# A change to a kernel

A Trainium2 kernel in raw Bass. Each change is traced through the code before it is run; then its result is given, and at the end why.

## The inputs

From the reference program:

~~~python
kernel_name = 'mk_conv_preact_d1_conv_nchw384_r2_6287c4'
_drawn_inputs = setup_inputs
def setup_inputs(seed: int=0):
    np.random.seed(seed)
    _w = jnp.asarray
    def _rec_inputs():
        import jax
        import jax.numpy as jnp
        _gk = jax.random.key(seed)
        x = -0.0001538 + 1 * jax.random.normal(jax.random.fold_in(_gk, 1), (16, 192, 32, 32), jnp.float32)
        return x
    x = _rec_inputs()
    def _L0_conv_setup():
        import jax, jax.numpy as jnp
        import numpy as np
        DIM = 192
        DIM_HEAD = 32
        NUM_HEAD = DIM // DIM_HEAD
        SCALE = DIM_HEAD ** (-0.5)
        key = jax.random.key(seed)
        k1, k2, k3, k4 = jax.random.split(key, 4)
        x = jax.random.normal(k1, (16, DIM, 32, 32), dtype=jnp.float32)
        qkv_w = jax.random.normal(k2, (3 * DIM, DIM), dtype=jnp.float32) * DIM ** (-0.5)
        proj_w = jax.random.normal(k3, (DIM, DIM), dtype=jnp.float32) * DIM ** (-0.5)
        proj_b = jax.random.normal(k4, (DIM,), dtype=jnp.float32) * 0.01
        return {'x': x, 'qkv_w': qkv_w, 'proj_w': proj_w, 'proj_b': proj_b}
    _L0_conv_all = _L0_conv_setup()
    _L0_conv_in = {k: v for k, v in _L0_conv_all.items() if k in ('qkv_w', 'proj_w', 'proj_b')}
    del _L0_conv_all
    return {'x': x, 'L0_conv_qkv_w': _L0_conv_in['qkv_w'], 'L0_conv_proj_w': _L0_conv_in['proj_w'], 'L0_conv_proj_b': _L0_conv_in['proj_b']}
def setup_inputs(seed=0):
    import zlib
    import numpy as np
    out = dict(_drawn_inputs(seed))
    spreads = {}
    factors = {'L0_conv_proj_b': 6.007}
    for name, (base, spread) in spreads.items():
        noise = np.random.default_rng([zlib.crc32(name.encode()), seed]).standard_normal(out[name].shape)
        drawn = base * np.exp(spread * noise) if base else spread * noise
        out[name] = jnp.asarray(drawn.astype(out[name].dtype))
    for name, factor in factors.items():
        out[name] = (out[name] * factor).astype(out[name].dtype)
    return out
~~~

## The kernel

This version passes the check below. Parts that the changes do not touch are left out, as marked.

~~~python
from contextlib import ExitStack
from math import sqrt
import numpy as np
import concourse.bass as bass
from concourse import mybir
F32 = mybir.dt.float32
F16 = mybir.dt.float16
ALU = mybir.AluOpType
ACT = mybir.ActivationFunctionType
AX_X = mybir.AxisListType.X
BATCH = 16
C = 192
H = W = 32
N = H * W
HEADS = 6
D = C // HEADS
GROUPS = 32
GROUP = C // GROUPS
EPS = 1e-5
SCALE = D ** -0.5
P = 128
HALF = 512
HALVES = N // HALF
TILES = N // P
PAIRS = HEADS // 2
SLOTS = PAIRS * TILES
CB = C - P
SCORE_UNITS = 4
SCORE_BANKS = 3
MAX_BANKS = 3
MAX_UNITS = SCORE_UNITS * SLOTS // MAX_BANKS
RING = 4
PAIR_RING = 4
STACK = 3 * D
SHIFTED = STACK + 2
SHIFT = 2.0 ** 15
LIMIT = 8192.0
XHAT_MAX = sqrt(GROUP * N)
PROJ_LIMIT = 64.0
LEAD = 12
SHIFT_SLOTS = {5: 1, 13: 2, 21: 0}
STATS_AT = ((8, 1), (9, 1), (10, 1), (11, 1))
STATS_OUT_SLOT, STATS_IN_SLOT = 18, 20
AGGREGATE_AT = (22, 2)
RSTD_SLOT = 23
NORM_OUT_SLOT, NORM_IN_SLOT = 0, 1
XHAT_AT = ((3, 3), (4, 1), (5, 3), (6, 1), (6, 3), (7, 3), (9, 1), (9, 3))
XLO_SLOTS = (8, 10)
QK_FIRST_SLOTS = (12, 13, 14, 15, 16, 17)
QK_SECOND_SLOTS = (19, 21, 22)
V_SECOND_SLOTS = (10, 13, 14, 15)
SHIFT_FIRST_SLOTS = {20: 0}
SHIFT_LAST_SLOTS = {4: 1, 12: 2}
XHAT_SECOND_AT = ((16, 1), (16, 3), (17, 1), (17, 3), (18, 1), (18, 3), (19, 1), (19, 3))
XLO_SECOND_SLOTS = (18, 20)
RSTD_SECOND_SLOT = 11
STACK_FIRST_SLOTS = {16: 0, 18: 1, 20: 2}
NORM_SECOND_SLOTS = (17, 19)
LOAD_SECOND_SLOT = 23
V_SLOTS = (7, 8, 9, 11)
QK_SLOTS = (12, 15, 19)
QK_LATE_SLOTS = (3, 4, 6)
PROJ_SLOTS = (17, 20, 22)
SUMS_SLOTS = {10: 0, 18: 1, 2: 2}
EXTRA_SLOTS = (*SHIFT_SLOTS, *V_SLOTS, *QK_SLOTS, *QK_LATE_SLOTS, *PROJ_SLOTS, *SUMS_SLOTS)
assert len(set(EXTRA_SLOTS)) == len(EXTRA_SLOTS)
STACK_SLOTS = {7: 0, 9: 1, 11: 2}
QK_READERS = ((0, 1), (0, 2), (1, 2))
LOAD_SLOT = 10
PAIR = 2
PAIRS_A_HEAD = TILES // PAIR
BIAS_AT = ((10, 1), (11, 3))
QUAD_AT = 1
ADDED = (2, 4, 8, 10)
READY = (2, 6, 8, 10)
HEADS_TAKEN = TILES
SUMS_SPREAD = TILES + 4
INVERTED = TILES + 5
INV_SPREAD = TILES + 6
INV_GATHERED = TILES + 7
DIVIDED = TILES + 10
MOVED = (23, 22, 22)
VALUES_UNIT, HEADS_UNIT = 2, 3
SHIFT_UNIT = 3
STATS = 4
GROUP_STEPS = 3
XHAT = 8
LO = 2
MOVE = 16
ATTN_MOVES = 4
LAST = PAIRS * BATCH - 1
BLOCKS = 3
Y_MOVES = 3
STACK_MOVES = 6
# ... lines 95 to 97 left out
        self.parity = at % 2
# ... lines 99 to 102 left out
        self.first, self.second = at == -2, at == -1
# ... lines 104 to 127 left out
    def maxed(self, s):
        if s < SLOTS - LEAD:
            return (self.b, self.parity, s + LEAD) if self.attend else None
        return (self.b + 1, 1 - self.parity, s + LEAD - SLOTS) if self.follow else None
# ... lines 132 to 135 left out
    def made(self, i):
        return (self.b + 2, self.parity) if i < len(self.qk_slots) else (self.b + 1, 1 - self.parity)
    def ordinal(self, slot):
        return self.extras + sum(self.extra(s) is not None for s in range(slot))
    def due(self, s, offset, every):
        at = s - offset
        if at % every == 0 and at >= 0 and self.attend:
            return [(self.b, self.parity, at // every)]
        if at % every == 0 and -SLOTS <= at < 0 and self.tail and not (self.closing and at == -every):
            return [(self.b - 1, 1 - self.parity, (at + SLOTS) // every)]
        return []
    def moved(self, s):
        return [x for p in range(PAIRS) for x in self.due(s, MOVED[p], TILES) if x[2] == p]
SPREAD = 4 * HALF // P
SETUP = 19
def run_steps(step):
    extras = 0
    for at in range(-3, BATCH + 1):
        st = Step(at, at, extras)
        step(st)
        extras = st.ordinal(SLOTS)
    return extras
def due(count):
    return count > 0
def group_norm_attention(nc, x, qkv_wT, proj_wT, proj_b, identity, out):
    with ExitStack() as ctx:
        def sb(name, shape, dt):
            return ctx.enter_context(nc.sbuf_tensor(name, shape, dt))
        def psum(name, shape):
            return ctx.enter_context(nc.psum_tensor(name, shape, F32))
        def sem(name):
            return ctx.enter_context(nc.semaphore(name))
        scores_ps = psum("scores_ps", [P, SCORE_BANKS, HALF])
        max_ps = psum("max_ps", [P, MAX_BANKS, HALF])
        extra_ps = psum("extra_ps", [P, HALF])
        heads_ps = psum("heads_ps", [P, HALF])
        q_stack = sb("q_stack", [P, 2, HEADS, N], F16)
        k_stack = sb("k_stack", [P, 2, HEADS, N], F16)
        v_sb = sb("v_sb", [P, 2, TILES, C], F32)
        probs = sb("probs", [P, 2, RING, N], F32)
        prob_pairs = sb("prob_pairs", [P, 2, PAIR_RING, N], F32)
# ... lines 177 to 181 left out
        qk_hi = sb("qk_hi", [P, 3, N], F16)
        qk_lo = sb("qk_lo", [P, 3, N], F16)
# ... lines 184 to 187 left out
        inv_rows = nc.dram_tensor("inv_rows", (4, HALF), F32, kind="Internal").ap()
# ... lines 189 to 193 left out
        attn_a_lo = sb("attn_a_lo", [P, N], F16)
        attn_b = sb("attn_b", [P, N], F16)
        x_res = sb("x_res", [P, BLOCKS, HALF], F32)
        w_f32 = prob_pairs[:, 0, 0:2, 0:3 * C]
        wp_f32 = prob_pairs[:, 0, 2:4, 0:C]
        w_abs = prob_pairs[:, 1, 0:2, 0:3 * C]
        wp_abs = prob_pairs[:, 1, 2:4, 0:C]
        w_hi = sb("w_hi", [P, 2, 3 * C], F16)
        w_lo = sb("w_lo", [P, 2, 3 * C], F16)
        wp_hi = sb("wp_hi", [P, 2, C], F16)
        wp_lo = sb("wp_lo", [P, 2, C], F16)
        bias = sb("bias", [P, 2], F32)
        ident = sb("ident", [P, P], F32)
        ones = sb("ones", [P, P], F32)
        l1_max = sb("l1_max", [P, 4], F32)
        unscale = sb("unscale", [P, 4], F32)
        rescale = sb("rescale", [P, 4], F32)
        proj_unscale = sb("proj_unscale", [P, 1], F32)
        exp_scale = sb("exp_scale", [P, 1], F32)
        half_stats = sb("half_stats", [P, 2, HALVES, 6], F32)
        stats_rows = nc.dram_tensor("stats_rows", (C, 6 * HALVES), F32, kind="Internal").ap()
        group_stats = sb("group_stats", [GROUPS, GROUP * 6 * HALVES], F32)
        group_mv = sb("group_mv", [GROUPS, 2], F32)
        var_eps = sb("var_eps", [GROUPS, 1], F32)
        neg_mu = sb("neg_mu", [GROUPS, 1], F32)
        minus_half = sb("minus_half", [GROUPS, 1], F32)
        group_norm = sb("group_norm", [GROUPS, 2], F32)
        norm_rows = nc.dram_tensor("norm_rows", (C, 2), F32, kind="Internal").ap()
        chan_norm = sb("chan_norm", [P, 2, 2, 2], F32)
        half_max = sb("half_max", [P, 2, TILES, HALVES], F32)
        neg_max = sb("neg_max", [P, 2 * TILES], F32)
        shift_rows = sb("shift_rows", [2 * TILES, 2, P], F16)
        const_loaded = sem("const_loaded")
        setup = sem("setup")
        l1_ready = sem("l1_ready")
        shift_set = sem("shift_set")
        x_loaded = [sem(f"x_loaded{i}") for i in range(2)]
        stats_step = sem("stats_step")
        stats_out = sem("stats_out")
        stats_in = sem("stats_in")
        stats_seen = sem("stats_seen")
        group_step = sem("group_step")
        rstd_step = sem("rstd_step")
        norm_out = sem("norm_out")
        norm_in = sem("norm_in")
# ... lines 239 to 267 left out
        def qk_bank(st, i):
            if not st.first or i == 0:
                return extra_ps[:, :]
            return heads_ps[:, :] if i == 1 else (scores_ps[:, i - 2, :] if i < 5 else max_ps[:, 0, :])
# ... lines 272 to 278 left out
        def _(sp):
            def load_x(j):
                sp.dma_start(x_sb[:, j % 2, 0, :], x[j, 0:P, :]).then_inc(x_loaded[j % 2], MOVE)
                for r in range(2):
                    sp.dma_start(x_sb[CB * r:CB * (r + 1), j % 2, 1, :], x[j, P:C, :]).then_inc(x_loaded[j % 2], MOVE)
            load_x(0)
            sp.dma_start(w_f32[:, 0, :], qkv_wT[0:P, :]).then_inc(const_loaded, MOVE)
            for r in range(2):
                sp.dma_start(w_f32[CB * r:CB * (r + 1), 1, :], qkv_wT[P:C, :]).then_inc(const_loaded, MOVE)
            sp.dma_start(wp_f32[:, 0, :], proj_wT[0:P, :]).then_inc(const_loaded, MOVE)
            for r in range(2):
                sp.dma_start(wp_f32[CB * r:CB * (r + 1), 1, :], proj_wT[P:C, :]).then_inc(const_loaded, MOVE)
            sp.dma_start(bias[:, :], proj_b).then_inc(const_loaded, MOVE)
            sp.dma_start(ident[:, :], identity).then_inc(const_loaded, MOVE)
            load_x(1)
            def write_stats(j):
                sp.wait_ge(stats_step, STATS * (j + 1))
                if due(j):
                    sp.wait_ge(stats_in, MOVE * j)
                for t, rows in enumerate((P, CB)):
                    sp.dma_start(stats_rows[P * t:P * t + rows, :],
                                 half_stats[0:rows, t, :, :].rearrange("p a b -> p (a b)")
                                 ).then_inc(stats_out, MOVE)
            def read_stats(j):
                sp.wait_ge(stats_out, 2 * MOVE * (j + 1))
                if due(j):
                    sp.wait_ge(group_step, GROUP_STEPS * j)
                sp.dma_start(group_stats[:, :],
                             stats_rows[:, :].rearrange("(g c) k -> g (c k)", c=GROUP)
                             ).then_inc(stats_in, MOVE)
            def write_norm(j):
                sp.wait_ge(rstd_step, 2 * (j + 1))
                if due(j):
                    sp.wait_ge(norm_in, 3 * MOVE * j)
                sp.dma_start(norm_rows[:, :].rearrange("(g c) k -> g c k", c=GROUP),
                             group_norm[:, :].unsqueeze(1).broadcast_to([GROUPS, GROUP, 2])
                             ).then_inc(norm_out, MOVE)
            def read_norm(j):
                sp.wait_ge(norm_out, MOVE * (j + 1))
                if due(j - 1):
                    sp.wait_ge(xhat_ready, XHAT * (j - 1))
                sp.dma_start(chan_norm[:, j % 2, 0, :], norm_rows[0:P, :]).then_inc(norm_in, MOVE)
                for r in range(2):
                    sp.dma_start(chan_norm[CB * r:CB * (r + 1), j % 2, 1, :],
                                 norm_rows[P:C, :]).then_inc(norm_in, MOVE)
            write_stats(0)
            read_stats(0)
            write_norm(0)
            write_stats(1)
            read_norm(0)
            read_stats(1)
            def stack_pair(par, p):
                for stack, row, parts in ((q_stack, 2 * D * p, (qk_hi, qk_lo, qk_hi)),
                                          (k_stack, C + 2 * D * p, (qk_hi, qk_hi, qk_lo))):
                    for n, part in enumerate(parts):
                        sp.dma_start(stack[D * n:D * (n + 1), par, 2 * p:2 * p + 2, :],
                                     part[row % P:row % P + 2 * D, row // P, :]).then_inc(stacked[p], MOVE)
            def step(st):
                b = st.b
                for s in range(SLOTS):
# ... lines 339 to 345 left out
                        read_stats(b + 3)
                    if st.first and s in STACK_FIRST_SLOTS:
                        sp.wait_ge(extra_freed, st.ordinal(s))
                        stack_pair(st.parity, STACK_FIRST_SLOTS[s])
                    if st.first and s == NORM_SECOND_SLOTS[0]:
                        write_norm(1)
                    if st.first and s == NORM_SECOND_SLOTS[1]:
                        read_norm(1)
                    if s in STACK_SLOTS and st.late:
                        sp.wait_ge(extra_freed, st.ordinal(QK_LATE_SLOTS[-1]) + 1)
# ... lines 356 to 407 left out
            for half in range(HALVES):
                sp.dma_start(out[BATCH - 1, P:C, HALF * half:HALF * (half + 1)],
                             x_res[CB * half:CB * (half + 1), 2, :]).then_inc(y_stored, MOVE)
            sp.wait_ge(y_stored, MOVE * (Y_MOVES * (BATCH - 1) + 2 * HALVES))
        @block.tensor
        def _(pe):
            pe.wait_ge(setup, 5)
            for i in range(4):
                ps = extra_ps[:, 0:C] if i == 3 else (scores_ps[:, i, 0:C] if i < 2 else max_ps[:, 0, 0:C])
                w = (wp_abs[:, :, :] if i == 3 else w_abs[:, :, C * i:C * (i + 1)])
                pe.matmul(ps, ones[:, :], w[:, 0, :], start=True, stop=False)
                last = pe.matmul(ps, ones[0:CB, :], w[0:CB, 1, :], start=False, stop=True)
            last.then_inc(l1_ready, 1)
            def in_groups(to, weights, moving, start, stop):
                for at in range(0, weights.shape[-1], D):
                    last = pe.matmul(to[at:at + D, :], weights[:, at:at + D], moving, start=start, stop=stop)
                return last
# ... lines 425 to 444 left out
            def fill(st, s, part):
# ... lines 446 to 450 left out
                if kind == "shift" and part == 0:
                    pe.wait_ge(neg_max_ready, PAIRS * st.shifted(i)[0] + i + 1)
                    last = pe.transpose(extra_ps[0:2 * TILES, 0:P], neg_max[:, :], ident[:, :])
                elif kind == "qk":
                    t, half = divmod(i, 2)
                    j, par = st.made(i)
                    if i == 0 and part == 0:
                        pe.wait_ge(xlo_ready, LO * (j + 1))
                    o, n = slice(P * t, P * (t + 1)), slice(HALF * half, HALF * (half + 1))
                    last = product(part, qk_bank(st, i), w_hi[:, :, o], w_lo[:, :, o], xhat_a_hi[:, par, n],
                                   xhat_a_lo[:, par, n], xhat_b[:, par, n])
                elif kind == "v":
                    par, o = 1 - st.parity, slice(2 * C, 3 * C)
                    n = slice(P * (2 * i + part), P * (2 * i + part + 1))
                    to = extra_ps[:, C * part:C * (part + 1)]
                    in_groups(to, xhat_a_hi[:, par, n], w_hi[:, 0, o], True, False)
# ... lines 467 to 513 left out
            def weigh(b, par, s):
# ... lines 515 to 518 left out
                for half in range(HALVES):
                    for a in range(2):
                        at, h = D * (2 * half + a), 2 * p + a
                        last = pe.matmul(heads_ps[at:at + D, :],
                                         v_sb[:, par, tile, D * h:D * (h + 1)],
                                         probs[:, a, s % RING, HALF * half:HALF * (half + 1)],
                                         start=(tile == 0), stop=(tile == TILES - 1))
                last.then_inc(heads_done, 1)
            pe.wait_ge(setup, SETUP)
            pe.wait_ge(shift_set, 1)
            def step(st):
                for s in range(SLOTS):
                    for u in range(SCORE_UNITS):
                        if st.attend:
                            score(st, s, u)
                        if u == VALUES_UNIT:
                            if s == 0 and st.tail:
                                weigh(st.b - 1, 1 - st.parity, SLOTS - 1)
                            elif s > 0 and st.attend:
                                weigh(st.b, st.parity, s - 1)
                        if u == 2 and st.extra(s) is not None and st.extra(s)[0] == "shift":
                            fill(st, s, 0)
                        if st.maxed(s) is not None:
                            row_max(st, s, u)
                        if u >= 2 and st.extra(s) is not None and st.extra(s)[0] != "shift":
                            fill(st, s, u - 2)
# ... lines 545 to 571 left out
        def _(act):
# ... lines 573 to 598 left out
            def split_heads(st, s):
                for j, par, p in st.due(s, DIVIDED + 1, TILES):
                    k = PAIRS * j + p
                    act.wait_ge(divided, k + 1)
                    if due(k):
                        act.wait_ge(attn_moved, MOVE * ATTN_MOVES * k)
                    nc.scalar.copy(heads_hi[:, :], heads_out[:, :]).then_inc(heads_hi_ready, 1)
            def normalise(st, k):
                t, hi, half = k // 4, k // 2 % 2, k % 2
                if k == 0:
                    act.wait_ge(norm_in, 3 * MOVE * (st.b + 3))
                    if due(st.b + 2):
                        act.wait_ge(xlo_ready, LO * (st.b + 2))
                n = slice(HALF * half, HALF * (half + 1))
                to = (xhat[:, t, n], (xhat_a_hi, xhat_b)[t][:, st.parity, n])[hi]
# ... lines 614 to 631 left out
            def step(st):
                for s in range(SLOTS):
                    take(st, s)
                    if st.attend:
                        for u in range(SCORE_UNITS):
                            a, half = divmod(u, 2)
                            g = SCORE_UNITS * (SLOTS * st.b + s) + u
                            if u == 0 and due(SLOTS * st.b + s - RING + 1):
                                act.wait_ge(heads_done, SLOTS * st.b + s - RING + 1)
                                was, q = divmod((s - RING) // PAIR, PAIRS_A_HEAD)
                                act.wait_ge(pairs_added, ADDED[-1] * (PAIRS * st.b + was) + ADDED[q])
                            act.wait_ge(scores_ready, g + 1)
                            nc.scalar.activation(probs[:, a, s % RING, HALF * half:HALF * (half + 1)],
                                                 scores_ps[:, u_bank(s, u), :], ACT.Exp,
                                                 scale=exp_scale[:, 0:1]).then_inc(probs_ready, 1)
                            between(st, s, u)
                    else:
                        for u in range(SCORE_UNITS):
                            between(st, s, u)
# ... lines 651 to 655 left out
        def _(pool):
            nc.gpsimd.memset(k_stack[STACK:SHIFTED, :, :, :], SHIFT).then_inc(shift_set, 1)
            def scale_rows(j):
                pool.wait_ge(group_step, GROUP_STEPS * (j + 1))
                if due(j):
                    pool.wait_ge(norm_out, MOVE * j)
                nc.gpsimd.tensor_tensor(group_norm[:, 0:1], var_eps[:, :], minus_half[:, :],
                                        ALU.pow).then_inc(rstd_step, 1)
                pool.wait_ge(rstd_step, 2 * j + 1)
                nc.gpsimd.tensor_tensor(group_norm[:, 1:2], neg_mu[:, :], group_norm[:, 0:1],
                                        ALU.mult).then_inc(rstd_step, 1)
            def step(st):
                for s in range(SLOTS):
# ... lines 669 to 695 left out
                    if st.attend and s % PAIR == 1 and not (k == LAST and q > QUAD_AT):
# ... lines 697 to 703 left out
                        if q == QUAD_AT:
                            for a in range(2):
                                pool.wait_ge(pairs_added, ADDED[-1] * k + ADDED[q] + a - 1)
                                nc.gpsimd.tensor_tensor(prob_pairs[:, a, q, :], prob_pairs[:, a, q, :],
                                                        prob_pairs[:, a, q - 1, :],
                                                        ALU.add).then_inc(pairs_added, 1)
                    if st.first and s == RSTD_SECOND_SLOT:
                        scale_rows(1)
                    if st.take_stats and s == RSTD_SLOT:
                        scale_rows(st.b + 3)
            scale_rows(0)
            run_steps(step)
        @block.vector
        def _(dve):
            def half_statistics(j, n):
                t, half = divmod(n, 2)
                if n == 0:
                    dve.wait_ge(x_loaded[j % 2], MOVE * 3 * (j // 2 + 1))
                    if due(j):
                        dve.wait_ge(stats_out, 2 * MOVE * j)
                nc.vector.bn_stats(half_stats[:, t, half, :],
                                   x_sb[:, j % 2, t, HALF * half:HALF * (half + 1)]).then_inc(stats_step, 1)
            def statistics(j):
                dve.wait_ge(stats_in, MOVE * (j + 1))
                if due(j):
                    dve.wait_ge(rstd_step, 2 * j)
                dve.sem_inc(stats_seen, 1)
                nc.vector.bn_aggr(group_mv[:, :], group_stats[:, :]).then_inc(group_step, 1)
                dve.wait_ge(group_step, GROUP_STEPS * j + 1)
                nc.vector.tensor_scalar(var_eps[:, :], group_mv[:, 1:2], EPS, None,
                                        ALU.add).then_inc(group_step, 1)
                nc.vector.tensor_scalar(neg_mu[:, :], group_mv[:, 0:1], -1.0, None,
                                        ALU.mult).then_inc(group_step, 1)
            nc.vector.memset(minus_half[:, :], -0.5)
            nc.vector.memset(ones[:, :], 1.0).then_inc(setup, 1)
            for n in range(2 * HALVES):
                half_statistics(0, n)
            dve.wait_ge(const_loaded, MOVE * 8)
            for t in range(2):
                for w, absolute in ((w_f32, w_abs), (wp_f32, wp_abs)):
                    nc.vector.scalar_tensor_tensor(out=absolute[:, t, :], in0=w[:, t, :], scalar=-1.0,
                                                   in1=w[:, t, :], op0=ALU.mult,
                                                   op1=ALU.max).then_inc(setup, 1)
            statistics(0)
            for n in range(2 * HALVES):
                half_statistics(1, n)
            dve.wait_ge(l1_ready, 1)
            nc.vector.tensor_reduce(l1_max[:, 0:2], scores_ps[:, 0:2, 0:C], AX_X, ALU.max).then_inc(setup, 1)
            nc.vector.tensor_reduce(l1_max[:, 2:3], max_ps[:, 0, 0:C], AX_X, ALU.max).then_inc(setup, 1)
            nc.vector.tensor_reduce(l1_max[:, 3:4], extra_ps[:, 0:C], AX_X, ALU.max).then_inc(setup, 1)
            dve.wait_ge(setup, 8)
            nc.vector.tensor_scalar(unscale[:, 0:3], l1_max[:, 0:3], XHAT_MAX / LIMIT, 1e-30,
                                    ALU.mult, ALU.max).then_inc(setup, 1)
            nc.vector.tensor_scalar(unscale[:, 3:4], l1_max[:, 3:4], 1.0 / PROJ_LIMIT, 1e-30,
                                    ALU.mult, ALU.max).then_inc(setup, 1)
            dve.wait_ge(setup, 10)
            nc.vector.reciprocal(rescale[:, :], unscale[:, :]).then_inc(setup, 1)
            nc.vector.tensor_scalar(exp_scale[:, :], unscale[:, 0:1], unscale[:, 1:2], SCALE,
                                    ALU.mult, ALU.mult)
            nc.vector.tensor_scalar(proj_unscale[:, :], unscale[:, 2:3], unscale[:, 3:4], None, ALU.mult)
            dve.wait_ge(setup, 11)
            for i in range(3):
                sec = slice(C * i, C * (i + 1))
                nc.vector.tensor_scalar(w_f32[:, :, sec], w_f32[:, :, sec], rescale[:, i:i + 1], None,
                                        ALU.mult).then_inc(setup, 1)
            nc.vector.tensor_scalar(wp_f32[:, :, :], wp_f32[:, :, :], rescale[:, 3:4], None,
                                    ALU.mult).then_inc(setup, 1)
            dve.wait_ge(setup, 15)
            nc.vector.tensor_copy(w_hi[:, :, :], w_f32[:, :, :]).then_inc(setup, 1)
            nc.vector.tensor_copy(wp_hi[:, :, :], wp_f32[:, :, :]).then_inc(setup, 1)
            dve.wait_ge(setup, 17)
            nc.vector.tensor_tensor(w_lo[:, :, :], w_f32[:, :, :], w_hi[:, :, :], ALU.subtract).then_inc(setup, 1)
            nc.vector.tensor_tensor(wp_lo[:, :, :], wp_f32[:, :, :], wp_hi[:, :, :],
                                    ALU.subtract).then_inc(setup, 1)
            statistics(1)
            def row_max(st, s, u):
                j, par, s = st.maxed(s)
                p, tile = divmod(s, TILES)
# ... lines 782 to 819 left out
            def step(st):
                for s in range(SLOTS):
                    for u in range(SCORE_UNITS):
                        if u == 0 and s > 0 and st.extra(s - 1) is not None and st.extra(s - 1)[0] != "shift":
                            read(st, s - 1)
                        if u == SHIFT_UNIT and st.extra(s) is not None and st.extra(s)[0] == "shift":
                            read(st, s)
                        if st.take_stats and (s, u) in STATS_AT:
                            half_statistics(st.b + 3, STATS_AT.index((s, u)))
                        if st.take_stats and (s, u) == AGGREGATE_AT:
                            statistics(st.b + 3)
                        if st.maxed(s) is not None:
                            row_max(st, s, u)
                    for j, par, p in st.due(s, INVERTED, TILES):
                        k = PAIRS * j + p
                        dve.wait_ge(sums_spread_out, MOVE * (k + 1))
                        if due(k):
                            dve.wait_ge(inv_gathered, MOVE * k)
                        nc.vector.reciprocal(inv_spread[:, :], sums_spread[:, :]).then_inc(inverted, 1)
                    if st.maxed(s) is not None and st.maxed(s)[2] % TILES == TILES - 1:
                        j, par, at = st.maxed(s)
                        for bank in range(MAX_BANKS):
                            dve.wait_ge(max_read[bank], MAX_UNITS * j
                                        + (SCORE_UNITS * (at + 1) - bank + MAX_BANKS - 1) // MAX_BANKS)
                        nc.vector.tensor_reduce(neg_max[:, :],
                                                half_max[:, :, :, :].rearrange("p a t h -> p (a t) h"),
                                                AX_X, ALU.max, negate=True).then_inc(neg_max_ready, 1)
# ... lines 847 to 864 left out
def u_bank(s, u):
    return (SCORE_UNITS * s + u) % SCORE_BANKS
def kernel(x, L0_conv_qkv_w, L0_conv_proj_w, L0_conv_proj_b):
    import concourse.bacc as bacc
    from concourse.bass_utils import run_bass_kernel_spmd
    paired = np.arange(C).reshape(PAIRS, 2, D).transpose(0, 2, 1).reshape(C)
    order = np.concatenate([paired, C + paired, np.arange(2 * C, 3 * C)])
    arrays = {
        "x": np.ascontiguousarray(x).reshape(BATCH, C, N),
        "qkv_wT": np.ascontiguousarray(np.asarray(L0_conv_qkv_w).T[:, order]),
        "proj_wT": np.ascontiguousarray(np.asarray(L0_conv_proj_w).T),
        "proj_b": np.ascontiguousarray(np.stack([np.asarray(L0_conv_proj_b)[0:P],
                                                np.tile(np.asarray(L0_conv_proj_b)[P:C], 2)], axis=1)),
        "identity": np.eye(P, dtype=np.float32),
    }
    nc = bacc.Bacc("TRN2", target_bir_lowering=False, num_devices=1)
    ins = [nc.dram_tensor(name, a.shape, mybir.dt.from_np(a.dtype), kind="ExternalInput").ap()
           for name, a in arrays.items()]
    out = nc.dram_tensor("out", (BATCH, C, N), F32, kind="ExternalOutput").ap()
# ... lines 884 to 887 left out
~~~

## The check

Each version is built for the chip and then run in the instruction-level simulator with its race detector on. The run must end, and the outputs must be finite and agree with the reference within bounds. A version can fail by a data race, a semaphore race, a deadlock, NaN or inf, wrong values, a read of memory that it has not written, or a refusal by the build. The simulator fills memory that was never written with NaN and refuses most reads of bytes that still belong to an earlier tile.

## Change 1, to the kernel above

~~~diff
--- before.py
+++ after.py
@@ -53,9 +53,11 @@
 SHIFT_LAST_SLOTS = {4: 1, 12: 2}
 XHAT_SECOND_AT = ((16, 1), (16, 3), (17, 1), (17, 3), (18, 1), (18, 3), (19, 1), (19, 3))
 XLO_SECOND_SLOTS = (18, 20)
-RSTD_SECOND_SLOT = 11
-STACK_FIRST_SLOTS = {16: 0, 18: 1, 20: 2}
-NORM_SECOND_SLOTS = (17, 19)
+RSTD_SECOND_SLOT = 2
+STACK_FIRST_SLOTS = {14: (0, (0,)), 16: (0, (1,)), 18: (1,), 20: (2,)}
+STATS_SECOND_SLOT = 17
+AGGREGATE_SECOND_SLOT = 1
+NORM_SECOND_SLOTS = (2, 4)
 LOAD_SECOND_SLOT = 23
 V_SLOTS = (7, 8, 9, 11)
 QK_SLOTS = (12, 15, 19)
@@ -147,7 +149,7 @@
     def moved(self, s):
         return [x for p in range(PAIRS) for x in self.due(s, MOVED[p], TILES) if x[2] == p]
 SPREAD = 4 * HALF // P
-SETUP = 19
+FIRST_AGGREGATED, FIRST_SPREAD = 2, 5
 def run_steps(step):
     extras = 0
     for at in range(-3, BATCH + 1):
@@ -157,7 +159,7 @@
     return extras
 def due(count):
     return count > 0
-def group_norm_attention(nc, x, qkv_wT, proj_wT, proj_b, identity, out):
+def group_norm_attention(nc, x, qkv_wT, proj_wT, proj_b, group_mean, identity, out):
     with ExitStack() as ctx:
         def sb(name, shape, dt):
             return ctx.enter_context(nc.sbuf_tensor(name, shape, dt))
@@ -194,10 +196,10 @@
         attn_a_lo = sb("attn_a_lo", [P, N], F16)
         attn_b = sb("attn_b", [P, N], F16)
         x_res = sb("x_res", [P, BLOCKS, HALF], F32)
-        w_f32 = prob_pairs[:, 0, 0:2, 0:3 * C]
-        wp_f32 = prob_pairs[:, 0, 2:4, 0:C]
-        w_abs = prob_pairs[:, 1, 0:2, 0:3 * C]
-        wp_abs = prob_pairs[:, 1, 2:4, 0:C]
+        w_f32 = prob_pairs[:, 0, 0:2, 0:4 * C]
+        w_abs = prob_pairs[:, 1, 0, 0:4 * C]
+        w_sum = prob_pairs[:, 1, 1, 0:4 * C]
+        means = probs[:, 0, 0:2, 0:2 * P]
         w_hi = sb("w_hi", [P, 2, 3 * C], F16)
         w_lo = sb("w_lo", [P, 2, 3 * C], F16)
         wp_hi = sb("wp_hi", [P, 2, C], F16)
@@ -216,16 +218,27 @@
         group_mv = sb("group_mv", [GROUPS, 2], F32)
         var_eps = sb("var_eps", [GROUPS, 1], F32)
         neg_mu = sb("neg_mu", [GROUPS, 1], F32)
-        minus_half = sb("minus_half", [GROUPS, 1], F32)
+        minus_half = sb("minus_half", [P, 2], F32)
+        first_stats = sb("first_stats", [P, 2, 2], F32)
+        first_offset = sb("first_offset", [P, 2], F32)
+        first_square = sb("first_square", [P, 2], F32)
+        first_var = sb("first_var", [P, 2], F32)
         group_norm = sb("group_norm", [GROUPS, 2], F32)
         norm_rows = nc.dram_tensor("norm_rows", (C, 2), F32, kind="Internal").ap()
         chan_norm = sb("chan_norm", [P, 2, 2, 2], F32)
         half_max = sb("half_max", [P, 2, TILES, HALVES], F32)
         neg_max = sb("neg_max", [P, 2 * TILES], F32)
         shift_rows = sb("shift_rows", [2 * TILES, 2, P], F16)
+        means_loaded = sem("means_loaded")
+        weights_loaded = sem("weights_loaded")
         const_loaded = sem("const_loaded")
         setup = sem("setup")
         l1_ready = sem("l1_ready")
+        qk_weights = sem("qk_weights")
+        other_weights = sem("other_weights")
+        first_step = sem("first_step")
+        first_mean = sem("first_mean")
+        first_norm = sem("first_norm")
         shift_set = sem("shift_set")
         x_loaded = [sem(f"x_loaded{i}") for i in range(2)]
         stats_step = sem("stats_step")
@@ -282,54 +295,48 @@
                 for r in range(2):
                     sp.dma_start(x_sb[CB * r:CB * (r + 1), j % 2, 1, :], x[j, P:C, :]).then_inc(x_loaded[j % 2], MOVE)
             load_x(0)
-            sp.dma_start(w_f32[:, 0, :], qkv_wT[0:P, :]).then_inc(const_loaded, MOVE)
-            for r in range(2):
-                sp.dma_start(w_f32[CB * r:CB * (r + 1), 1, :], qkv_wT[P:C, :]).then_inc(const_loaded, MOVE)
-            sp.dma_start(wp_f32[:, 0, :], proj_wT[0:P, :]).then_inc(const_loaded, MOVE)
-            for r in range(2):
-                sp.dma_start(wp_f32[CB * r:CB * (r + 1), 1, :], proj_wT[P:C, :]).then_inc(const_loaded, MOVE)
+            sp.dma_start(means, group_mean).then_inc(means_loaded, MOVE)
+            for w, cols in ((qkv_wT, slice(0, 3 * C)), (proj_wT, slice(3 * C, 4 * C))):
+                sp.dma_start(w_f32[:, 0, cols], w[0:P, :]).then_inc(weights_loaded, MOVE)
+                for r in range(2):
+                    sp.dma_start(w_f32[CB * r:CB * (r + 1), 1, cols], w[P:C, :]).then_inc(weights_loaded, MOVE)
             sp.dma_start(bias[:, :], proj_b).then_inc(const_loaded, MOVE)
             sp.dma_start(ident[:, :], identity).then_inc(const_loaded, MOVE)
             load_x(1)
             def write_stats(j):
                 sp.wait_ge(stats_step, STATS * (j + 1))
-                if due(j):
-                    sp.wait_ge(stats_in, MOVE * j)
+                if due(j - 1):
+                    sp.wait_ge(stats_in, MOVE * (j - 1))
                 for t, rows in enumerate((P, CB)):
                     sp.dma_start(stats_rows[P * t:P * t + rows, :],
                                  half_stats[0:rows, t, :, :].rearrange("p a b -> p (a b)")
                                  ).then_inc(stats_out, MOVE)
             def read_stats(j):
-                sp.wait_ge(stats_out, 2 * MOVE * (j + 1))
-                if due(j):
-                    sp.wait_ge(group_step, GROUP_STEPS * j)
+                sp.wait_ge(stats_out, 2 * MOVE * j)
+                if due(j - 1):
+                    sp.wait_ge(group_step, GROUP_STEPS * (j - 1))
                 sp.dma_start(group_stats[:, :],
                              stats_rows[:, :].rearrange("(g c) k -> g (c k)", c=GROUP)
                              ).then_inc(stats_in, MOVE)
             def write_norm(j):
-                sp.wait_ge(rstd_step, 2 * (j + 1))
-                if due(j):
-                    sp.wait_ge(norm_in, 3 * MOVE * j)
+                sp.wait_ge(rstd_step, 2 * j)
+                if due(j - 1):
+                    sp.wait_ge(norm_in, 3 * MOVE * (j - 1))
                 sp.dma_start(norm_rows[:, :].rearrange("(g c) k -> g c k", c=GROUP),
                              group_norm[:, :].unsqueeze(1).broadcast_to([GROUPS, GROUP, 2])
                              ).then_inc(norm_out, MOVE)
             def read_norm(j):
-                sp.wait_ge(norm_out, MOVE * (j + 1))
+                sp.wait_ge(norm_out, MOVE * j)
                 if due(j - 1):
                     sp.wait_ge(xhat_ready, XHAT * (j - 1))
                 sp.dma_start(chan_norm[:, j % 2, 0, :], norm_rows[0:P, :]).then_inc(norm_in, MOVE)
                 for r in range(2):
                     sp.dma_start(chan_norm[CB * r:CB * (r + 1), j % 2, 1, :],
                                  norm_rows[P:C, :]).then_inc(norm_in, MOVE)
-            write_stats(0)
-            read_stats(0)
-            write_norm(0)
             write_stats(1)
-            read_norm(0)
-            read_stats(1)
-            def stack_pair(par, p):
-                for stack, row, parts in ((q_stack, 2 * D * p, (qk_hi, qk_lo, qk_hi)),
-                                          (k_stack, C + 2 * D * p, (qk_hi, qk_hi, qk_lo))):
+            def stack_pair(par, p, of=(0, 1)):
+                both = ((q_stack, 2 * D * p, (qk_hi, qk_lo, qk_hi)), (k_stack, C + 2 * D * p, (qk_hi, qk_hi, qk_lo)))
+                for stack, row, parts in (both[i] for i in of):
                     for n, part in enumerate(parts):
                         sp.dma_start(stack[D * n:D * (n + 1), par, 2 * p:2 * p + 2, :],
                                      part[row % P:row % P + 2 * D, row // P, :]).then_inc(stacked[p], MOVE)
@@ -346,10 +353,12 @@
                         read_stats(b + 3)
                     if st.first and s in STACK_FIRST_SLOTS:
                         sp.wait_ge(extra_freed, st.ordinal(s))
-                        stack_pair(st.parity, STACK_FIRST_SLOTS[s])
-                    if st.first and s == NORM_SECOND_SLOTS[0]:
+                        stack_pair(st.parity, *STACK_FIRST_SLOTS[s])
+                    if st.first and s == STATS_SECOND_SLOT:
+                        read_stats(1)
+                    if st.second and s == NORM_SECOND_SLOTS[0]:
                         write_norm(1)
-                    if st.first and s == NORM_SECOND_SLOTS[1]:
+                    if st.second and s == NORM_SECOND_SLOTS[1]:
                         read_norm(1)
                     if s in STACK_SLOTS and st.late:
                         sp.wait_ge(extra_freed, st.ordinal(QK_LATE_SLOTS[-1]) + 1)
@@ -411,12 +420,19 @@
             sp.wait_ge(y_stored, MOVE * (Y_MOVES * (BATCH - 1) + 2 * HALVES))
         @block.tensor
         def _(pe):
-            pe.wait_ge(setup, 5)
-            for i in range(4):
-                ps = extra_ps[:, 0:C] if i == 3 else (scores_ps[:, i, 0:C] if i < 2 else max_ps[:, 0, 0:C])
-                w = (wp_abs[:, :, :] if i == 3 else w_abs[:, :, C * i:C * (i + 1)])
-                pe.matmul(ps, ones[:, :], w[:, 0, :], start=True, stop=False)
-                last = pe.matmul(ps, ones[0:CB, :], w[0:CB, 1, :], start=False, stop=True)
+            pe.wait_ge(means_loaded, MOVE)
+            for step_done, column in ((FIRST_AGGREGATED, 0), (FIRST_SPREAD, 1)):
+                pe.wait_ge(first_step, step_done)
+                for t in range(2):
+                    to, o = heads_ps[:, 2 * column + t:2 * column + t + 1], slice(P * t, P * (t + 1))
+                    pe.matmul(to, means[:, 0, o], first_stats[:, 0, column:column + 1], start=True, stop=False)
+                    last = pe.matmul(to, means[0:CB, 1, o], first_stats[0:CB, 1, column:column + 1],
+                                     start=False, stop=True)
+                last.then_inc(first_mean, 1)
+            pe.wait_ge(setup, 4)
+            for i in range(2):
+                last = pe.matmul(scores_ps[:, i, 0:2 * C], ones[:, :], w_sum[:, 2 * C * i:2 * C * (i + 1)],
+                                 start=True, stop=True)
             last.then_inc(l1_ready, 1)
             def in_groups(to, weights, moving, start, stop):
                 for at in range(0, weights.shape[-1], D):
@@ -455,11 +471,15 @@
                     t, half = divmod(i, 2)
                     j, par = st.made(i)
                     if i == 0 and part == 0:
+                        if st.first:
+                            pe.wait_ge(qk_weights, 1)
                         pe.wait_ge(xlo_ready, LO * (j + 1))
                     o, n = slice(P * t, P * (t + 1)), slice(HALF * half, HALF * (half + 1))
                     last = product(part, qk_bank(st, i), w_hi[:, :, o], w_lo[:, :, o], xhat_a_hi[:, par, n],
                                    xhat_a_lo[:, par, n], xhat_b[:, par, n])
                 elif kind == "v":
+                    if st.second and i == 0 and part == 0:
+                        pe.wait_ge(other_weights, 1)
                     par, o = 1 - st.parity, slice(2 * C, 3 * C)
                     n = slice(P * (2 * i + part), P * (2 * i + part + 1))
                     to = extra_ps[:, C * part:C * (part + 1)]
@@ -524,7 +544,7 @@
                                          probs[:, a, s % RING, HALF * half:HALF * (half + 1)],
                                          start=(tile == 0), stop=(tile == TILES - 1))
                 last.then_inc(heads_done, 1)
-            pe.wait_ge(setup, SETUP)
+            pe.wait_ge(const_loaded, 2 * MOVE)
             pe.wait_ge(shift_set, 1)
             def step(st):
                 for s in range(SLOTS):
@@ -606,7 +626,10 @@
             def normalise(st, k):
                 t, hi, half = k // 4, k // 2 % 2, k % 2
                 if k == 0:
-                    act.wait_ge(norm_in, 3 * MOVE * (st.b + 3))
+                    if st.first:
+                        act.wait_ge(first_norm, 2)
+                    else:
+                        act.wait_ge(norm_in, 3 * MOVE * (st.b + 2))
                     if due(st.b + 2):
                         act.wait_ge(xlo_ready, LO * (st.b + 2))
                 n = slice(HALF * half, HALF * (half + 1))
@@ -656,12 +679,12 @@
         def _(pool):
             nc.gpsimd.memset(k_stack[STACK:SHIFTED, :, :, :], SHIFT).then_inc(shift_set, 1)
             def scale_rows(j):
-                pool.wait_ge(group_step, GROUP_STEPS * (j + 1))
-                if due(j):
-                    pool.wait_ge(norm_out, MOVE * j)
-                nc.gpsimd.tensor_tensor(group_norm[:, 0:1], var_eps[:, :], minus_half[:, :],
+                pool.wait_ge(group_step, GROUP_STEPS * j)
+                if due(j - 1):
+                    pool.wait_ge(norm_out, MOVE * (j - 1))
+                nc.gpsimd.tensor_tensor(group_norm[:, 0:1], var_eps[:, :], minus_half[0:GROUPS, 0:1],
                                         ALU.pow).then_inc(rstd_step, 1)
-                pool.wait_ge(rstd_step, 2 * j + 1)
+                pool.wait_ge(rstd_step, 2 * (j - 1) + 1)
                 nc.gpsimd.tensor_tensor(group_norm[:, 1:2], neg_mu[:, :], group_norm[:, 0:1],
                                         ALU.mult).then_inc(rstd_step, 1)
             def step(st):
@@ -707,11 +730,16 @@
                                 nc.gpsimd.tensor_tensor(prob_pairs[:, a, q, :], prob_pairs[:, a, q, :],
                                                         prob_pairs[:, a, q - 1, :],
                                                         ALU.add).then_inc(pairs_added, 1)
-                    if st.first and s == RSTD_SECOND_SLOT:
+                    if st.second and s == RSTD_SECOND_SLOT:
                         scale_rows(1)
                     if st.take_stats and s == RSTD_SLOT:
                         scale_rows(st.b + 3)
-            scale_rows(0)
+            pool.wait_ge(first_step, FIRST_SPREAD + 2)
+            nc.gpsimd.tensor_tensor(chan_norm[:, 0, :, 0], first_var[:, :], minus_half[:, :],
+                                    ALU.pow).then_inc(first_norm, 1)
+            pool.wait_ge(first_norm, 1)
+            nc.gpsimd.tensor_tensor(chan_norm[:, 0, :, 1], first_offset[:, :], chan_norm[:, 0, :, 0],
+                                    ALU.mult).then_inc(first_norm, 1)
             run_steps(step)
         @block.vector
         def _(dve):
@@ -719,17 +747,19 @@
                 t, half = divmod(n, 2)
                 if n == 0:
                     dve.wait_ge(x_loaded[j % 2], MOVE * 3 * (j // 2 + 1))
-                    if due(j):
-                        dve.wait_ge(stats_out, 2 * MOVE * j)
+                    if j == 1:
+                        dve.wait_ge(first_step, FIRST_AGGREGATED)
+                    elif due(j):
+                        dve.wait_ge(stats_out, 2 * MOVE * (j - 1))
                 nc.vector.bn_stats(half_stats[:, t, half, :],
                                    x_sb[:, j % 2, t, HALF * half:HALF * (half + 1)]).then_inc(stats_step, 1)
             def statistics(j):
-                dve.wait_ge(stats_in, MOVE * (j + 1))
-                if due(j):
-                    dve.wait_ge(rstd_step, 2 * j)
+                dve.wait_ge(stats_in, MOVE * j)
+                if due(j - 1):
+                    dve.wait_ge(rstd_step, 2 * (j - 1))
                 dve.sem_inc(stats_seen, 1)
                 nc.vector.bn_aggr(group_mv[:, :], group_stats[:, :]).then_inc(group_step, 1)
-                dve.wait_ge(group_step, GROUP_STEPS * j + 1)
+                dve.wait_ge(group_step, GROUP_STEPS * (j - 1) + 1)
                 nc.vector.tensor_scalar(var_eps[:, :], group_mv[:, 1:2], EPS, None,
                                         ALU.add).then_inc(group_step, 1)
                 nc.vector.tensor_scalar(neg_mu[:, :], group_mv[:, 0:1], -1.0, None,
@@ -738,44 +768,65 @@
             nc.vector.memset(ones[:, :], 1.0).then_inc(setup, 1)
             for n in range(2 * HALVES):
                 half_statistics(0, n)
-            dve.wait_ge(const_loaded, MOVE * 8)
             for t in range(2):
-                for w, absolute in ((w_f32, w_abs), (wp_f32, wp_abs)):
-                    nc.vector.scalar_tensor_tensor(out=absolute[:, t, :], in0=w[:, t, :], scalar=-1.0,
-                                                   in1=w[:, t, :], op0=ALU.mult,
-                                                   op1=ALU.max).then_inc(setup, 1)
-            statistics(0)
-            for n in range(2 * HALVES):
-                half_statistics(1, n)
+                nc.vector.bn_aggr(first_stats[:, t, :],
+                                  half_stats[:, t, :, :].rearrange("p a b -> p (a b)")).then_inc(first_step, 1)
+            dve.wait_ge(weights_loaded, 6 * MOVE)
+            nc.vector.scalar_tensor_tensor(out=w_abs, in0=w_f32[:, 1, :], scalar=-1.0, in1=w_f32[:, 1, :],
+                                           op0=ALU.mult, op1=ALU.max).then_inc(setup, 1)
+            dve.wait_ge(first_mean, 1)
+            nc.vector.tensor_tensor(first_offset[:, :], first_stats[:, :, 0], heads_ps[:, 0:2],
+                                    ALU.subtract).then_inc(first_step, 1)
+            dve.wait_ge(first_step, FIRST_AGGREGATED + 1)
+            nc.vector.tensor_tensor(first_square[:, :], first_offset[:, :], first_offset[:, :],
+                                    ALU.mult).then_inc(first_step, 1)
+            dve.wait_ge(first_step, FIRST_AGGREGATED + 2)
+            nc.vector.tensor_tensor(first_stats[:, :, 1], first_stats[:, :, 1], first_square[:, :],
+                                    ALU.add).then_inc(first_step, 1)
+            nc.vector.scalar_tensor_tensor(out=w_sum, in0=w_f32[:, 0, :], scalar=-1.0, in1=w_f32[:, 0, :],
+                                           op0=ALU.mult, op1=ALU.max).then_inc(setup, 1)
+            dve.wait_ge(setup, 3)
+            nc.vector.scalar_tensor_tensor(out=w_sum, in0=w_abs, scalar=0.5, in1=w_sum,
+                                           op0=ALU.mult, op1=ALU.add).then_inc(setup, 1)
+            dve.wait_ge(first_mean, 2)
+            nc.vector.tensor_scalar(first_offset[:, :], heads_ps[:, 0:2], -1.0, None, ALU.mult).then_inc(first_step, 1)
+            nc.vector.tensor_scalar(first_var[:, :], heads_ps[:, 2:4], EPS, None, ALU.add).then_inc(first_step, 1)
             dve.wait_ge(l1_ready, 1)
-            nc.vector.tensor_reduce(l1_max[:, 0:2], scores_ps[:, 0:2, 0:C], AX_X, ALU.max).then_inc(setup, 1)
-            nc.vector.tensor_reduce(l1_max[:, 2:3], max_ps[:, 0, 0:C], AX_X, ALU.max).then_inc(setup, 1)
-            nc.vector.tensor_reduce(l1_max[:, 3:4], extra_ps[:, 0:C], AX_X, ALU.max).then_inc(setup, 1)
-            dve.wait_ge(setup, 8)
+            for i in range(2):
+                nc.vector.tensor_reduce(l1_max[:, 2 * i:2 * i + 2],
+                                        scores_ps[:, i, 0:2 * C].rearrange("p (s c) -> p s c", s=2), AX_X,
+                                        ALU.max).then_inc(setup, 1)
+            dve.wait_ge(setup, 6)
             nc.vector.tensor_scalar(unscale[:, 0:3], l1_max[:, 0:3], XHAT_MAX / LIMIT, 1e-30,
                                     ALU.mult, ALU.max).then_inc(setup, 1)
             nc.vector.tensor_scalar(unscale[:, 3:4], l1_max[:, 3:4], 1.0 / PROJ_LIMIT, 1e-30,
                                     ALU.mult, ALU.max).then_inc(setup, 1)
-            dve.wait_ge(setup, 10)
+            dve.wait_ge(setup, 8)
             nc.vector.reciprocal(rescale[:, :], unscale[:, :]).then_inc(setup, 1)
+            dve.wait_ge(setup, 9)
+            for i in range(4):
+                sec = slice(C * i, C * (i + 1))
+                nc.vector.tensor_scalar(w_f32[:, :, sec], w_f32[:, :, sec], rescale[:, i:i + 1], None,
+                                        ALU.mult).then_inc(setup, 1)
+                if i == 1:
+                    dve.wait_ge(setup, 11)
+                    nc.vector.tensor_copy(w_hi[:, :, 0:2 * C], w_f32[:, :, 0:2 * C]).then_inc(setup, 1)
+                    dve.wait_ge(setup, 12)
+                    nc.vector.tensor_tensor(w_lo[:, :, 0:2 * C], w_f32[:, :, 0:2 * C], w_hi[:, :, 0:2 * C],
+                                            ALU.subtract).then_inc(qk_weights, 1)
             nc.vector.tensor_scalar(exp_scale[:, :], unscale[:, 0:1], unscale[:, 1:2], SCALE,
                                     ALU.mult, ALU.mult)
             nc.vector.tensor_scalar(proj_unscale[:, :], unscale[:, 2:3], unscale[:, 3:4], None, ALU.mult)
-            dve.wait_ge(setup, 11)
-            for i in range(3):
-                sec = slice(C * i, C * (i + 1))
-                nc.vector.tensor_scalar(w_f32[:, :, sec], w_f32[:, :, sec], rescale[:, i:i + 1], None,
-                                        ALU.mult).then_inc(setup, 1)
-            nc.vector.tensor_scalar(wp_f32[:, :, :], wp_f32[:, :, :], rescale[:, 3:4], None,
-                                    ALU.mult).then_inc(setup, 1)
-            dve.wait_ge(setup, 15)
-            nc.vector.tensor_copy(w_hi[:, :, :], w_f32[:, :, :]).then_inc(setup, 1)
-            nc.vector.tensor_copy(wp_hi[:, :, :], wp_f32[:, :, :]).then_inc(setup, 1)
-            dve.wait_ge(setup, 17)
-            nc.vector.tensor_tensor(w_lo[:, :, :], w_f32[:, :, :], w_hi[:, :, :], ALU.subtract).then_inc(setup, 1)
-            nc.vector.tensor_tensor(wp_lo[:, :, :], wp_f32[:, :, :], wp_hi[:, :, :],
-                                    ALU.subtract).then_inc(setup, 1)
-            statistics(1)
+            dve.wait_ge(setup, 14)
+            nc.vector.tensor_copy(w_hi[:, :, 2 * C:3 * C], w_f32[:, :, 2 * C:3 * C]).then_inc(setup, 1)
+            nc.vector.tensor_copy(wp_hi[:, :, :], w_f32[:, :, 3 * C:4 * C]).then_inc(setup, 1)
+            for n in range(2 * HALVES):
+                half_statistics(1, n)
+            dve.wait_ge(setup, 16)
+            nc.vector.tensor_tensor(w_lo[:, :, 2 * C:3 * C], w_f32[:, :, 2 * C:3 * C], w_hi[:, :, 2 * C:3 * C],
+                                    ALU.subtract)
+            nc.vector.tensor_tensor(wp_lo[:, :, :], w_f32[:, :, 3 * C:4 * C], wp_hi[:, :, :],
+                                    ALU.subtract).then_inc(other_weights, 1)
             def row_max(st, s, u):
                 j, par, s = st.maxed(s)
                 p, tile = divmod(s, TILES)
@@ -826,6 +877,8 @@
                             read(st, s)
                         if st.take_stats and (s, u) in STATS_AT:
                             half_statistics(st.b + 3, STATS_AT.index((s, u)))
+                        if st.second and (s, u) == (AGGREGATE_SECOND_SLOT, 0):
+                            statistics(1)
                         if st.take_stats and (s, u) == AGGREGATE_AT:
                             statistics(st.b + 3)
                         if st.maxed(s) is not None:
@@ -869,12 +922,19 @@
     from concourse.bass_utils import run_bass_kernel_spmd
     paired = np.arange(C).reshape(PAIRS, 2, D).transpose(0, 2, 1).reshape(C)
     order = np.concatenate([paired, C + paired, np.arange(2 * C, 3 * C)])
+    same = np.where(np.arange(C)[:, None] // GROUP == np.arange(C)[None, :] // GROUP,
+                    np.float32(1.0 / GROUP), np.float32(0.0))
+    to = np.concatenate([np.arange(P), np.arange(P, C), np.arange(P, C)])
+    means = np.zeros((P, 2, 2 * P), np.float32)
+    means[:, 0, :] = same[0:P][:, to]
+    means[0:CB, 1, :] = same[P:C][:, to]
     arrays = {
         "x": np.ascontiguousarray(x).reshape(BATCH, C, N),
         "qkv_wT": np.ascontiguousarray(np.asarray(L0_conv_qkv_w).T[:, order]),
         "proj_wT": np.ascontiguousarray(np.asarray(L0_conv_proj_w).T),
         "proj_b": np.ascontiguousarray(np.stack([np.asarray(L0_conv_proj_b)[0:P],
                                                 np.tile(np.asarray(L0_conv_proj_b)[P:C], 2)], axis=1)),
+        "group_mean": means,
         "identity": np.eye(P, dtype=np.float32),
     }
     nc = bacc.Bacc("TRN2", target_bir_lowering=False, num_devices=1)
~~~

### Trace

1. The diff, hunk by hunk.
 - Constants: RSTD_SECOND_SLOT, STACK_FIRST_SLOTS and NORM_SECOND_SLOTS change; STATS_SECOND_SLOT and AGGREGATE_SECOND_SLOT are new; SETUP is removed; FIRST_AGGREGATED=2, FIRST_SPREAD=5.
 - Aliases: `w_f32` is 4*C wide; `w_abs` and `w_sum` lie in prob_pairs; `means` lies in probs.
 - New small SBUF tensors first_*; minus_half is [P, 2]; seven new semaphores.
 - SP: the weight loads count weights_loaded, means_loaded and const_loaded; the statistics transfers count from image 1; stack_pair gains `of`.
 - PE: two mean products into heads_ps columns 0 to 3; L1 sums from w_sum; waits qk_weights, other_weights and const_loaded.
 - ACT: image 0 waits first_norm. Pool: image 0's norm goes directly into chan_norm.
 - DVE: image 0 is aggregated directly from half_stats; the setup chain is reordered; statistics(1) moves into the second step.
 - Host: the group_mean matrix.

2. Setup counts on DVE. ones gives 1, w_abs 2, w_sum 3, and the combined w_sum 4, after `dve.wait_ge(setup, 3)`. PE waits 4. The two reductions give 5 and 6, the unscales 7 and 8, the reciprocal 9. Scales 0 and 1 give 10 and 11, w_hi gives 12, scales 2 and 3 give 13 and 14, and the last copies 15 and 16. The waits 6, 8, 9, 11, 12, 14 and 16 all match. Numerically, partitions 64 to 127 of block 1 repeat partitions 0 to 63, so the factor 0.5 makes the sum over 128 rows right.

3. Loads. weights_loaded receives 2*(1+2)=6 transfers and is waited at 6*16. const_loaded receives bias and ident, waited at 2*16 by PE before any transpose. Four sections need 768 columns against 1024 in prob_pairs. means needs 2 x 256 columns of probs. It is last read by PE before scores_ready lets ACT write probs.

4. first_step. The two bn_aggr give 2, the offset 3, the square 4, the spread 5, the negated mean 6 and first_var 7. PE's second product waits 5, after DVE's read of heads_ps[:, 0:2]; DVE's second read waits first_mean 2. Starting at column 1 clears bits over the bank but not the data, and the earlier group is finished. Each DVE instruction there has at most one PSUM input. Pool waits 7. minus_half was written by an earlier DVE instruction than the one giving 7.

5. Question: is every DVE read of what DVE just wrote guarded? The offset to the square waits first_step 3; the square to the spread waits 4; w_abs and w_sum wait setup 3; w_f32 to w_hi waits 11 or 14; w_hi to w_lo waits 12 or 16. The one remaining is the new reader of half_stats:
 `for n in range(2 * HALVES): half_statistics(0, n)` then `nc.vector.bn_aggr(first_stats[:, t, :], half_stats[:, t, :, :]...)`.
 The four bn_stats increment stats_step to 4. Before the first bn_aggr no wait stands: the old `dve.wait_ge(const_loaded, MOVE * 8)` is gone, and weights_loaded is waited only after both aggregations. In half_statistics(0, 0) the only wait is x_loaded, for the input. n=0,1 write t=0; n=2,3 write t=1. bn_aggr t=0 follows n=3, and bn_aggr t=1 reads what n=3 wrote with one instruction between.

6. Does queue order close it? The Trainium skill (VectorE, on the DRAIN) says that the drain does not make a same-engine read-after-write safe and that such an edge needs a semaphore. It also says that one intervening DVE op removed the staleness measured. In that measured sense t=0 has n=2 and n=3 between, and t=1 has bn_aggr t=0 between, so silicon may give right numbers. That is a timing observation and not an ordering. No completion of bn_stats is observed by DVE before bn_aggr reads. The old path went through `sp.wait_ge(stats_step, ...)` and DMA, which did order it. Even the reverse hazard is guarded, by `dve.wait_ge(first_step, FIRST_AGGREGATED)` for image 1. A race detector that asks for a semaphore edge reports half_stats here, on every schedule.

7. Image 1's statistics. write_stats(1) waits stats_step 8 and brings stats_out to 32. read_stats(1) at first slot 17 waits 32 and gives stats_in 16. statistics(1) in second slot 1 waits 16, then group_step 1, and ends at 3. scale_rows(1) waits 3, then rstd_step 1, and ends at 2. write_norm(1) waits 2 and read_norm(1) waits norm_out 16, giving norm_in 48. ACT at b=-1 waits 3*16*1=48. Middle trip j=2: half_statistics waits stats_out 32, write_stats waits stats_in 16, read_stats waits stats_out 64 and group_step 3. Last trip j=15: read_stats waits 480 and group_step 42. All are consistent. Readers of stats_seen, whose count shifts by one, are in left-out lines if anywhere, so that point is not guessed at.

8. Deadlock at the start. SP blocks in write_stats(1) until DVE does image 1's bn_stats. DVE needs l1_ready, which needs weights and means issued before that block, and load_x(1), also issued before. Pool needs only first_step 7. No cycle appears. In the second step SP blocks at slot 2 for DVE's slot 1, whose input SP sent in the first step.

9. Stack split. q of pair 0 is rows 0 to 63, block t=0, products i=0,1 at slots 12 and 13; slot 14 waits ordinal(14), which counts both. k of pair 0 starts at row 192, block t=1, i=2,3 at slots 14 and 15; slot 16 covers them. Pair 1 and pair 2 need block t=2, i=4,5 at slots 16 and 17, covered at slot 18. stacked[0] still receives six transfers. Which engine increments extra_freed is in the left-out part of read and take.

10. PSUM and weights. PE's first qk product waits `qk_weights`, which follows DVE's reads of scores_ps and heads_ps, so reusing those banks is ordered. V waits `other_weights`, incremented by wp_lo after w_lo's section 2C:3C on the same engine. exp_scale is also earlier on DVE, and ACT uses it only after scores that follow that wait. chan_norm[:, 0] is next written by read_norm(2) after xhat_ready 8.

11. Weighing. Counts, layouts and values hold where printed. An unclosed place is bn_aggr reading half_stats straight after bn_stats with no wait on stats_step, met first and on every run. It should be reported as a data race on SBUF, unless the detector accepts queue order on one engine. The forecast is a data race, with a pass as the alternative.

Verdict before the run: it fails with a data race (chance of passing: 27 in 100).

### Result

The version failed with a data race.

~~~text
RaceCondition: Single-core race (core 0)
READ(half_stats) without proper synchronization with prior op WRITE(half_stats) which is DVE instruction #3, but this READ is only synchronized with DVE instructions through #0.
Prior Instruction I-31722 : DVE BNStats wait:S[x_loaded0]>=48 out=[dt.float32@half_stats_set:[[24, 128], [1, 6]]] in=[dt.float32@x_sb_set:[[4096, 128], [1, 512]]]  update:S[stats_step]++1
Current Instruction I-31726 : DVE BNStatsAggregate out=[dt.float32@first_stats_set:[[4, 128], [1, 2]]] in=[dt.float32@half_stats_set:[[24, 128], [1, 12]]]  update:S[first_step]++1
~~~

## Why change 1 failed

Another version passed the same check. Against the failing version:

~~~diff
--- before.py
+++ after.py
@@ -734,6 +734,7 @@
                         scale_rows(1)
                     if st.take_stats and s == RSTD_SLOT:
                         scale_rows(st.b + 3)
+            pool.wait_ge(shift_set, 1)
             pool.wait_ge(first_step, FIRST_SPREAD + 2)
             nc.gpsimd.tensor_tensor(chan_norm[:, 0, :, 0], first_var[:, :], minus_half[:, :],
                                     ALU.pow).then_inc(first_norm, 1)
@@ -769,6 +770,7 @@
             for n in range(2 * HALVES):
                 half_statistics(0, n)
             for t in range(2):
+                dve.wait_ge(stats_step, HALVES * (t + 1))
                 nc.vector.bn_aggr(first_stats[:, t, :],
                                   half_stats[:, t, :, :].rearrange("p a b -> p (a b)")).then_inc(first_step, 1)
             dve.wait_ge(weights_loaded, 6 * MOVE)
~~~

Rule, from the message: a DVE read of bytes an earlier DVE instruction wrote must be covered by an observed completion; queue order is not counted.

`half_statistics(0, n)` issues four `bn_stats`, each raising `stats_step`. After the two memsets, the n=0 one is DVE instruction #3, I-31722. Then `bn_aggr(first_stats[:, t, :], half_stats[:, t, :, :]...)` runs as I-31726 with no wait, so DVE is synchronized only through #0. Before the change the aggregation read `group_stats`, filled through `sp.wait_ge(stats_step, STATS * (j + 1))`, the DMAs of `write_stats` and `read_stats` and `dve.wait_ge(stats_in, MOVE * (j + 1))`; the direct read dropped that chain.

`dve.wait_ge(stats_step, HALVES * (t + 1))` waits 2, then 4: exactly the two halves each block needs. It cures the missing edge and does not merely silence the check. The passing version also adds `pool.wait_ge(shift_set, 1)` before Pool's first `tensor_tensor`. That line touches neither `half_stats` nor DVE, so it has no part in the reported race, and the message does not show whether it was needed.

Chip (not run): the Trainium skill's VectorE page says the DRAIN does not make a same-engine read-after-write safe, yet one intervening DVE op removed the staleness measured. Here n=2 and n=3 stand between the t=0 reader and its last writer, and the first `bn_aggr` between n=3 and the t=1 reader. Right numbers are likely, but `bn_stats` into `bn_aggr` was not measured, so harm stays unclear.

The trace in hindsight. The forecast was right, by the true cause. Steps 5 and 6 decided it: no wait on `stats_step` between `bn_stats` and `bn_aggr`, and queue order not accepted as completion. Recounted: `setup` reaches 16, `first_step` 7, image 15 waits `stats_out` 480 and `group_step` 42. The result settles step 11's doubt whether the detector accepts queue order on one engine, for this DVE read after a DVE write: it does not. Steps 7 and 9 left `stats_seen` and `extra_freed` to unprinted lines; the passing version leaves the printed counts of both steps as they were. The trace named no second fault, and the run stopped at the first, so it does not show whether the Pool wait added by the repair answers another.

To carry over. When a change makes an engine read directly what a DMA path used to carry, list the waits that path held and check that a wait or an explicit drain shows the new reader its same-engine writer's completion, since DVE queue order and the DRAIN after every DVE op do not count as completion.
